# A change to a kernel

A Trainium2 kernel in raw Bass. Each change is traced through the code before it is run; then its result is given, and at the end why.

## The inputs

From the reference program:

~~~python
kernel_name = 'mk_decoder_preln_d1_seqx_r4_6592c0'
~~~

The reference program's inputs, by name, type and shape:

~~~text
x: float32 [32, 100, 256]
ctx_1024: float32 [32, 361, 256]
mask_Bx1x1xS2_if1: int32 [32, 1, 1, 361]
L0_attn_wq: float32 [1024, 256]
L0_attn_wk: float32 [1024, 256]
L0_attn_wv: float32 [1024, 256]
L0_attn_wo: float32 [256, 1024]
L0_xattn_Wq: float32 [256, 256]
L0_xattn_bq: float32 [256]
L0_xattn_Wk: float32 [256, 256]
L0_xattn_bk: float32 [256]
L0_xattn_Wv: float32 [256, 256]
L0_xattn_bv: float32 [256]
L0_xattn_Wo: float32 [256, 256]
L0_xattn_bo: float32 [256]
L0_ffn_centroids: float32 [8, 256]
L0_ffn_w1: float32 [8, 256, 1024]
L0_ffn_b1: float32 [8, 1024]
L0_ffn_w2: float32 [8, 1024, 256]
L0_ffn_b2: float32 [8, 256]
L0_ffn_gamma: float32 [8, 256]
L0_ffn_beta: float32 [8, 256]
~~~

## The kernel

This version passes the check below. Parts that the changes do not touch are left out, as marked.

~~~python
from contextlib import ExitStack
import concourse.bass as bass
from concourse import mybir
F32 = mybir.dt.float32
F32R = mybir.dt.float32r
I32 = mybir.dt.int32
U32 = mybir.dt.uint32
ALU = mybir.AluOpType
ACT = mybir.ActivationFunctionType
AX_X = mybir.AxisListType.X
B, S, D = 32, 100, 256
KD = D // 128
# ... lines 13 to 15 left out
QUAD = 4
QUADS = B // QUAD
QT_TOK = QUAD * S
GH = 4
GB = H1 // GH
# ... lines 21 to 24 left out
S2E = S2 + 1
H2, HD2 = 16, 16
KT = [121, 121, 119]
# ... lines 28 to 30 left out
E, F = 8, 1024
NF = F // 128
T = 256
TILES = (B * S + E * (T - 1)) // T
SLOTS = TILES * T
ROWW = D + 1
# ... lines 37 to 41 left out
def constants(nc, c):
    with nc.semaphore("pool_step") as pool_step, nc.Block() as block:
        @block.gpsimd
        def _(pool):
            pool.memset(c.empty[:, 0:D], 0.0).then_inc(pool_step, 1)
            pool.memset(c.empty[:, D:ROWW], NO_TOKEN).then_inc(pool_step, 1)
            pool.memset(c.ident[:], 0.0).then_inc(pool_step, 1)
            pool.memset(c.neg_ident[:], 0.0).then_inc(pool_step, 1)
            pool.memset(c.minus_half[:], -0.5).then_inc(pool_step, 1)
            pool.memset(c.ones_f[:], 1.0).then_inc(pool_step, 1)
            pool.memset(c.before[:], 1.0).then_inc(pool_step, 1)
            pool.memset(c.head_of_8[:], 1.0).then_inc(pool_step, 1)
            pool.wait_ge(pool_step, 8)
            pool.affine_select(out=c.ident[:], in_=c.ident[:], compare_op=ALU.not_equal, fill=1.0, base=0,
                               pattern=[[-1, 128]], channel_multiplier=1).then_inc(pool_step, 1)
            pool.affine_select(out=c.neg_ident[:], in_=c.neg_ident[:], compare_op=ALU.not_equal, fill=-1.0, base=0,
                               pattern=[[-1, 128]], channel_multiplier=1).then_inc(pool_step, 1)
            pool.affine_select(out=c.before[:], in_=c.before[:], compare_op=ALU.is_gt, fill=0.0, base=0,
                               pattern=[[1, S]], channel_multiplier=-1).then_inc(pool_step, 1)
            pool.affine_select(out=c.head_of_8[:], in_=c.head_of_8[:], compare_op=ALU.is_ge, fill=0.0, base=0,
                               pattern=[[-HD2, HG]], channel_multiplier=1).then_inc(pool_step, 1)
            pool.wait_ge(pool_step, 12)
            pool.affine_select(out=c.head_of_8[:], in_=c.head_of_8[:], compare_op=ALU.is_ge, fill=0.0, base=HD2 - 1,
# ... lines 65 to 72 stand in the diff
            dve.tensor_copy(c.ones_r[:], c.ones_f[:])
class Shared:
    pass
def reach(eng, semaphore, value):
    if isinstance(value, int) and value <= 0:
        return
    eng.wait_ge(semaphore, value)
def at_batch(tensor, b, cols):
    if isinstance(b, int):
        return tensor[:, b, cols]
    return tensor[:, bass.ds(b, 1), cols].rearrange("p b d -> p (b d)")
def self_attention(nc, c, x, wqkT, wvT, woT, v_dram, xs):
    with ExitStack() as ctx:
        def sb(name, shape, dt=F32):
            return ctx.enter_context(nc.sbuf_tensor(name, shape, dt))
        def psum(name, shape, dt=F32):
            return ctx.enter_context(nc.psum_tensor(name, shape, dt))
        def sem(name):
            return ctx.enter_context(nc.semaphore(name))
# ... lines 92 to 106 left out
        q_hi = sb("q_hi1", [128, 2, GH * S], F32R)
# ... lines 108 to 122 left out
        pool_passed = sem("pool_passed_a")
# ... lines 124 to 140 left out
        q_hi_ready = sem("q_hi_ready")
# ... lines 142 to 158 left out
        def pair_keys(copy, r, a):
            rows = slice(64 * a, 64 * a + 64)
            out = k_pair[rows, r % 2, 0:GH * 2 * S].rearrange("p (h g j) -> p h g j", h=GH, g=2)[:, :, a, :]
            src = k_t[rows, r // GB, GH * S * (r % GB):GH * S * (r % GB + 1)]
            return copy(out, src.rearrange("p (h j) -> p h j", h=GH))
        def bank(f):
            return ps_s[f] if f < KD else ps_t[f % 2] if f < FQ + 2 else ps_p[f % 2]
# ... lines 166 to 178 left out
        def spread(copy, f, a):
            t, dst = (f - FQ) // 2, (q_t if (f - FQ) % 2 == 0 else k_t)
            src = bank(f)[64 * a:64 * a + 64, 0:QT_TOK].rearrange("p (i s) -> p i s", s=S)
# ... lines 182 to 185 left out
        def turned_part(g, a, odd):
            src = ps_ot[64 * a:64 * a + 64, 0:4 * S].rearrange("p (g w k two) -> p g w k two", g=2, w=2, two=2)
# ... lines 188 to 193 left out
        def _(sp):
# ... lines 195 to 199 left out
            sp.dma_start(xs.rearrange("(k p) d -> p k d", p=128),
                         c.empty[:].unsqueeze(1).to_broadcast([128, SLOTS // 128, ROWW])).then_inc(c.xs_cleared, 16)
# ... lines 202 to 215 left out
        def _(act):
# ... lines 217 to 228 left out
            def leading_bits(q):
                for k in range(KD):
                    act.wait_ge(filled, q * FILLS + (k + 1))
                    act.copy(x_hi[:, k], bank(k)[:, 0:QT_TOK]).then_inc(drained_act, 1)
# ... lines 233 to 235 left out
            def round_operands(q, r):
# ... lines 237 to 239 left out
                act.copy(q_hi[:, r % 2], q_t[:, r // GB, GH * S * (r % GB):GH * S * (r % GB + 1)]
                         ).then_inc(q_hi_ready, 1)
            def quad(q, last):
# ... lines 243 to 247 left out
                for r in range(-1, ROUNDS + TAIL):
                    for f in values_in(r):
# ... lines 250 to 253 left out
                        act.copy(v_tok[0:64, i % 2, 512 * v:512 * (v + 1)], bank(f)[0:64, :]).then_inc(drained_act, 1)
# ... lines 255 to 265 left out
                    for g in in_round(r - 2)[0:1]:
# ... lines 267 to 269 left out
                        for a in range(2):
                            for odd in range(2):
                                src, hi, _ = turned_part(g, a, odd)
                                act.copy(hi, src).then_inc(ot_copied_act, 1)
# ... lines 274 to 282 left out
        def _(pool):
            pool.memset(v_ext[:, :, :, HD1:HD1 + 1], 1.0).then_inc(ones_ready, 1)
            pool.memset(k_pair[:].bitcast(F32), 0.0).then_inc(pairs_cleared, 1)
            def inverse_root(q):
                pool.wait_ge(mv_ready, q * QUAD + QUAD)
                pool.sem_inc(pool_passed, 1)
                pool.tensor_scalar(var_eps[:], mv[:, :, 1], EPS, None, ALU.add).then_inc(eps_added, 1)
# ... lines 290 to 307 left out
        def _(dve):
            def add_stats(q, i):
                dve.bn_stats(stats[:, i], at_batch(c.x, q * QUAD + i, slice(0, D))).then_inc(stats_ready, 1)
            def moments(q):
                dve.wait_ge(stats_ready, q * QUAD + QUAD)
                dve.sem_inc(dve_passed, 1)
                for i in range(QUAD):
                    dve.bn_aggr(mv[:, i], stats[:, i]).then_inc(mv_ready, 1)
            def low_bits(i):
                dve.wait_ge(w_hi_ready, i + 1)
                dve.tensor_tensor(w_lo[:, i], w_stage[:, i % 2], w_hi[:, i].bitcast(F32),
                                  ALU.subtract).then_inc(w_lo_ready, 1)
# ... lines 320 to 324 left out
            def normalize(q, i):
                dve.wait_ge(rstd_ready, q + 1)
                dve.tensor_scalar(xn[:, i], at_batch(c.x, q * QUAD + i, slice(0, D)), mv[:, i, 0:1],
                                  rstd[:, i:i + 1], ALU.subtract, ALU.mult).then_inc(xn_ready, 1)
# ... lines 329 to 335 left out
            def trailing_bits(q):
                for k in range(KD):
                    dve.wait_ge(drained_act, q * FILLS + (k + 1))
                    dve.tensor_tensor(x_lo[:, k], bank(k)[:, 0:QT_TOK], x_hi[:, k].bitcast(F32),
                                      ALU.subtract).then_inc(drained_dve, 1)
# ... lines 341 to 343 left out
            def quad(q, last):
# ... lines 345 to 356 left out
                for r in range(-1, ROUNDS + TAIL):
# ... lines 358 to 364 left out
                    for g in in_round(r - 3)[0:1]:
                        if g == 2 * GB:
                            dve.wait_ge(y_ready, q * QUAD + 2)
                        for a in range(2):
                            dve.wait_ge(ot_copied_act, q * 2 * GQ + (2 * g + 2 * a + 2))
                            for odd in range(2):
                                src, hi, lo = turned_part(g, a, odd)
                                dve.tensor_tensor(lo, src, hi.bitcast(F32), ALU.subtract).then_inc(ot_copied_dve, 1)
                    for f in values_in(r):
# ... lines 374 to 377 left out
                        dve.tensor_copy(v_tok[64:S, i % 2, 512 * v:512 * (v + 1)],
                                        bank(f)[64:S, :]).then_inc(drained_dve, 1)
                    for g in in_round(r - 2):
# ... lines 381 to 386 left out
                        dve.tensor_tensor(o_norm[:, g % 2].rearrange("p (h d) -> p h d", h=GH), o[:, :, 0:HD1],
                                          recip[:, g % 2].unsqueeze(2).to_broadcast([S, GH, HD1]),
                                          ALU.mult).then_inc(o_ready, 1)
# ... lines 390 to 394 left out
                    for g in in_round(r - 3):
                        if last_round_of_pair(r - 3):
# ... lines 397 to 399 left out
                            dve.tensor_tensor(xb, ps_y[i // 2][0:S, D * (i % 2):D * (i % 2 + 1)], xb,
                                              ALU.add).then_inc(x1_ready, 1)
# ... lines 402 to 410 left out
        def _(pe):
# ... lines 412 to 431 left out
            def quad(q, last):
# ... lines 433 to 449 left out
                for r in range(-1, ROUNDS + TAIL):
# ... lines 451 to 454 left out
                    if pair:
                        pe.wait_ge(q_hi_ready, q * ROUNDS + (r + 1))
# ... lines 457 to 520 left out
                    for g in in_round(r - 2):
                        pe.wait_ge(o_ready, q * GQ + (g + 1))
                        if g == 0:
                            reach(pe, x1_ready, q * QUAD)
# ... lines 525 to 534 left out
            quad(0, False)
            with pe.Fori(1, QUADS - 1) as q:
                quad(q, False)
# ... lines 538 to 544 stand in the diff
        def psum(name, shape, dt=F32):
            return ctx.enter_context(nc.psum_tensor(name, shape, dt))
        def sem(name):
            return ctx.enter_context(nc.semaphore(name))
# ... lines 549 to 557 left out
        bq_sb = sb("bq", [128, KD])
        bk_sb = sb("bk", [128, KD])
        bv_sb = sb("bv", [128, KD])
        bo_sb = sb("bo", [S, D])
# ... lines 562 to 564 left out
        mask_b = sb("mask_b", [B, S2E], I32)
        bias_b = sb("bias_b", [B, S2E], F32R)
        c_t = sb("c_t", [128, 2, KD, S2])
        c_hi = sb("c_hi", [128, 2, KD, S2E], F32R)
        c_lo = sb("c_lo", [128, 2, KD, S2E], F32R)
        stats = sb("stats2", [S, 6])
        mv = sb("mv2", [S, 2])
        var_eps = sb("var_eps2", [S, 1])
# ... lines 573 to 582 stand in the diff
        v_ext = sb("v_ext2", [KP, 2, 3, H2, 32])
        row_max = sb("row_max2", [S, 2, H2])
        neg_max = sb("neg_max", [HG, 2, S], F32R)
# ... lines 586 to 597 left out
        pool_passed = sem("pool_passed")
# ... lines 599 to 618 left out
        xt_filled = sem("xt_filled")
        q_filled = sem("q_filled")
        k_filled = sem("k_filled")
# ... lines 622 to 635 stand in the diff
        max_ready = sem("max2_ready")
        shifted_ready = sem("shifted2_ready")
        probs_ready = sem("probs2_ready")
# ... lines 639 to 643 left out
        ot_ready = sem("ot2_ready")
        ot_copied = sem("ot2_copied")
        y_ready = sem("y2_ready")
# ... lines 647 to 653 stand in the diff
            return b + 1 if f in (MT0, V0, V1, V2) else b + 2
        def exists(b, f):
            return not isinstance(b, int) or 0 <= fill_of(b, f) < B
        def bank(p, f):
            return ps_p[(FILLS * p + f) % 2]
        def emptied(eng, b, f):
            n = fill_of(b, f)
# ... lines 661 to 667 stand in the diff
                eng.wait_ge(mt_copied, n * 2 + (2 if f == MT1 else 1))
            else:
                eng.wait_ge(v_copied, n * 3 + {V0: 1, V1: 2, V2: 3}[f])
# ... lines 671 to 680 left out
        def more(b, ahead):
            return not isinstance(b, int) or b + ahead < B
        block = ctx.enter_context(nc.Block())
        @block.sync
        def _(sp):
            for dst, src in ((wk_st, wk), (wv_st, wv), (wq_sb, wq), (wo_sb, wo)):
                sp.dma_start(dst[:], src.rearrange("(k p) n -> p k n", p=128)).then_inc(w_loaded, 16)
            sp.dma_start(bq_sb[:], bq).then_inc(w_loaded, 16)
            sp.dma_start(bk_sb[:], bk).then_inc(w_loaded, 16)
            sp.dma_start(bv_sb[:], bv).then_inc(w_loaded, 16)
            sp.dma_start(bo_sb[:], bo.rearrange("(o n) -> o n", o=1).to_broadcast([S, D])).then_inc(w_loaded, 16)
            def context(b, p):
                reach(sp, c_lo_ready, b - 1)
                src = ctxT[row(b)].rearrange("o (k p) s -> p (o k) s", p=128) if not isinstance(b, int) else (
                    ctxT[b].rearrange("(k p) s -> p k s", p=128))
# ... lines 696 to 701 stand in the diff
            sp.dma_start(mask_b[:, 0:S2], mask).then_inc(mask_b_loaded, 16)
            sp.wait_ge(bias_ready, 1)
# ... lines 704 to 736 stand in the diff
            over_batches(sp, step)
        @block.gpsimd
        def _(pool):
            pool.memset(mask_t[:], 0).then_inc(mask_cleared, 1)
            pool.memset(mask_b[:], 1).then_inc(mask_cleared, 1)
            pool.memset(c_hi[:, :, :, S2:S2E].bitcast(F32), 0.0).then_inc(pad_ready, 1)
            pool.memset(c_lo[:, :, :, S2:S2E].bitcast(F32), 0.0).then_inc(pad_ready, 1)
            pool.wait_ge(pad_ready, 2)
            pool.memset(q2[96:98].bitcast(F32), 1.0).then_inc(pad_ready, 1)
            pool.wait_ge(pad_ready, 3)
            pool.memset(k2[96:98].bitcast(F32), 1.0).then_inc(pad_ready, 1)
# ... lines 748 to 750 left out
            pool.tensor_scalar(bias_b[:], mask_b[:], 0.0, NEG, ALU.is_equal, ALU.mult).then_inc(bias_ready, 1)
# ... lines 752 to 758 left out
            def split_context(b, p):
                pool.wait_ge(ctx_loaded[p], (b - p) * 8 + 16)
                reach(pool, v_filled, (b - 2) * 3 + 3)
                reach(pool, k_filled, (b - 2) * 2 + 2)
                pool.sem_inc(pool_passed, 1)
                pool.tensor_copy(c_hi[:, p, :, 0:S2], c_t[:, p]).then_inc(c_hi_ready, 1)
                pool.wait_ge(c_hi_ready, b + 1)
                pool.tensor_tensor(c_lo[:, p, :, 0:S2], c_t[:, p], c_hi[:, p, :, 0:S2].bitcast(F32),
                                   ALU.subtract).then_inc(c_lo_ready, 1)
            def inverse_root(b):
                pool.wait_ge(mv_ready, b + 1)
                pool.sem_inc(pool_passed, 1)
                pool.tensor_scalar(var_eps[:], mv[:, 1:2], EPS, None, ALU.add).then_inc(eps_added, 1)
                pool.wait_ge(eps_added, b + 1)
                pool.tensor_tensor(rstd[:], var_eps[:], c.minus_half[0:S, 0:1], ALU.pow).then_inc(rstd_ready, 1)
            def add_output_bias(b):
                pool.wait_ge(xn_ready, b + 1)
# ... lines 776 to 797 stand in the diff
                col = key_live[:, :, b:b + 1] if isinstance(b, int) else key_live[:, :, bass.ds(b, 1)]
                pool.tensor_copy(v_ext[:, p, :, :, HD2:HD2 + 1].rearrange("p k h o -> p k (h o)"),
# ... lines 800 to 816 stand in the diff
                    live(b + 1, 1 - p)
                    add_output_bias(b + 1)
                if more(b, 3):
# ... lines 820 to 822 left out
        def _(act):
# ... lines 824 to 826 left out
            def x_turned(b, pp):
                act.wait_ge(xt_filled, b + 1)
                reach(act, q_filled, b)
# ... lines 830 to 844 stand in the diff
                f = (V0, V1, V2)[kt]
                act.wait_ge(v_filled, b * 3 + (kt + 1))
                if kt == 0:
                    reach(act, pv_ready, (b - 2) * 4 + 4)
                n = KT[kt]
                act.copy(v_ext[0:n, pp, kt, :, 0:HD2],
                         bank(1 - pp, f)[0:n, 0:D].rearrange("p (h d) -> p h d", h=H2)).then_inc(v_copied, 1)
            def maxima(b, p, half):
                f, it = (MT0, 1 - p) if half == 0 else (MT1, p)
                act.wait_ge(mt_filled, b * 2 + (half + 1))
                reach(act, max_placed[half], b * 16)
                act.activation(neg_max[:, half], bank(it, f)[0:HG, 0:S], ACT.Copy, scale=-1.0).then_inc(mt_copied, 1)
                act.wait_ge(mt_copied, b * 2 + (half + 1))
                reach(act, shifted_ready, (b - 2) * 12 + (6 * half + 6))
                act.dma_start(q2[97:98, p, 2 * half:2 * half + 2].rearrange("p u g (a s) -> p (u g a) s", a=2).bitcast(F32),
                              neg_max[:, half].unsqueeze(1).bitcast(F32)).then_inc(max_placed[half], 16)
            def exps(b, u, kt):
                if kt == 0:
                    reach(act, pv_ready, b * 4 + (u - 1))
                i = 3 * u + kt
                act.wait_ge(shifted_ready, b * 12 + (i + 1))
                act.sem_inc(act_passed, 1)
                act.activation(probs[0:KT[kt], u % 2, kt], ps_t[i % 2][0:KT[kt], 0:4 * S], ACT.Exp,
                               scale=HD2 ** -0.5).then_inc(probs_ready, 1)
            def raw_out(b):
                act.wait_ge(pv_ready, b * 4 + 4)
                reach(act, raw_turned, b)
                act.copy(o_raw[:], ps_o[:, 0:4 * S]).then_inc(raw_copied, 1)
            def turned_out(b):
                act.wait_ge(ot_ready, b + 1)
                reach(act, y_ready, b)
                for k in range(KD):
                    ins = act.activation(o_t[:, S * k:S * (k + 1)], ps_f[:, S * k:S * (k + 1)], ACT.Identity,
                                         bias=bv_sb[:, k:k + 1])
# ... lines 879 to 891 left out
            def step(b, p):
# ... lines 893 to 920 left out
                if more(b, 1):
# ... lines 922 to 927 left out
            for half in range(2):
                act.wait_ge(max_placed[half], 16 * B)
        @block.vector
        def _(dve):
            for j, (hi, lo, st) in enumerate(((wk_hi, wk_lo, wk_st), (wv_hi, wv_lo, wv_st))):
                dve.wait_ge(w_hi_ready, j + 1)
                dve.tensor_tensor(lo[:], st[:], hi[:].bitcast(F32), ALU.subtract).then_inc(w_lo_ready, 1)
            def norm_stats(b):
                reach(dve, xn_ready, b)
                dve.bn_stats(stats[:], at_batch(c.x, b, slice(0, D))).then_inc(stats_ready, 1)
                dve.wait_ge(stats_ready, b + 1)
                dve.sem_inc(dve_passed, 1)
                dve.bn_aggr(mv[:], stats[:]).then_inc(mv_ready, 1)
            def normalize(b):
                dve.wait_ge(rstd_ready, b + 1)
                reach(dve, xt_filled, b)
                dve.tensor_scalar(xn[:], at_batch(c.x, b, slice(0, D)), mv[:, 0:1], rstd[:], ALU.subtract,
                                  ALU.mult).then_inc(xn_ready, 1)
            def keys(b, pp, g):
                dve.wait_ge(k_hi_ready, b * 2 + (g + 1))
# ... lines 948 to 953 stand in the diff
                dve.wait_ge(scores_ready, b * H2 + (h + 1))
                dve.sem_inc(dve_passed, 1)
                dve.reduce_max(row_max[:, p, h:h + 1], ps_s[h % 2][0:S, 0:S2], AX_X).then_inc(max_ready, 1)
            def maxima(b, p, first, end):
                for h in range(first, end):
                    maximum(b, p, h)
            def quotients(b):
# ... lines 961 to 964 left out
                dve.tensor_tensor(o_norm[:].rearrange("p (h d) -> p h d", h=H2), o[:, :, 0:HD2],
                                  recip[:].unsqueeze(2).to_broadcast([S, H2, HD2]), ALU.mult).then_inc(o_ready, 1)
            def residual(b):
                dve.wait_ge(y_ready, b + 1)
                dve.wait_ge(bo_added, b + 1)
                xb = at_batch(c.x, b, slice(0, D))
                dve.tensor_tensor(xb, ps_f[0:S, 0:D], xb, ALU.add).then_inc(x2_ready, 1)
            def route_stats(b):
# ... lines 973 to 975 left out
                dve.bn_stats(stats, at_batch(c.x, b, slice(0, D)))
            dve.wait_ge(w_lo_ready, 2)
            norm_stats(0)
            normalize(0)
# ... lines 980 to 988 stand in the diff
            def step(b, p):
                first = isinstance(b, int) and b == 0
                nxt = more(b, 1)
                if nxt:
                    maxima(b + 1, 1 - p, 0, 2)
                if more(b, 3):
                    norm_stats(b + 3)
                if nxt:
                    maxima(b + 1, 1 - p, 2, 4)
                if more(b, 2):
                    keys(b + 2, p, 0)
                if nxt:
                    maxima(b + 1, 1 - p, 4, 5)
# ... lines 1002 to 1008 stand in the diff
                    maxima(b + 1, 1 - p, 8, 9)
                if more(b, 3):
                    normalize(b + 3)
                if nxt:
                    maxima(b + 1, 1 - p, 9, 10)
                if not (isinstance(b, int) and b < 2):
                    route_stats(b - 2)
                if nxt:
                    maxima(b + 1, 1 - p, 10, 14)
                if not first:
                    residual(b - 1)
                if nxt:
                    maxima(b + 1, 1 - p, 14, 16)
# ... lines 1022 to 1027 left out
        def _(pe):
# ... lines 1029 to 1032 left out
            def turn_x(b, p):
                bank_free(pe, b, XT)
                pe.wait_ge(xn_ready, fill_of(b, XT) + 1)
                for k in range(KD):
                    ins = pe.transpose(bank(p, XT)[:, S * k:S * (k + 1)], xn[:, 128 * k:128 * (k + 1)],
                                       c.ident[0:S, 0:S])
                ins.then_inc(xt_filled, 1)
            def queries(b, p):
                bank_free(pe, b, Q0)
                pe.wait_ge(xt_copied, fill_of(b, Q0) + 1)
                for g in range(KD):
                    for k in range(KD):
                        ins = pe.matmul(bank(p, Q0)[:, S * g:S * (g + 1)], wq_sb[:, k, 128 * g:128 * (g + 1)],
                                        x_t[:, S * k:S * (k + 1)], start=(k == 0), stop=(k == KD - 1))
                ins.then_inc(q_filled, 1)
            def keys(b, p, g):
# ... lines 1049 to 1051 left out
                for k in range(KD):
                    cols = slice(128 * g, 128 * (g + 1))
# ... lines 1054 to 1056 left out
            def values(b, p, kt):
                f = (V0, V1, V2)[kt]
                bank_free(pe, b, f)
                rows = slice(KT0[kt], KT0[kt] + KT[kt])
# ... lines 1061 to 1064 left out
            def turn_maxima(b, p, half):
# ... lines 1066 to 1068 left out
                pe.wait_ge(max_ready, n * H2 + (HG * half + HG))
                pe.transpose(bank(p, f)[0:HG, 0:S], row_max[:, par, HG * half:HG * (half + 1)],
                             c.ident[0:S, 0:S]).then_inc(mt_filled, 1)
            def scores(b, p, h):
                if h % HG == 0:
                    pe.wait_ge(packed[p][h // HG], (b - p) * (PACKS * 8) + PACKS * 16)
# ... lines 1075 to 1078 left out
            def shifted(b, p, u, kt):
# ... lines 1080 to 1083 left out
                rows = slice(KT0[kt], KT0[kt] + n)
# ... lines 1085 to 1134 left out
            def step(b, p):
                first = isinstance(b, int) and b == 0
                nxt, next2 = more(b, 1), more(b, 2)
# ... lines 1138 to 1210 left out
    def sb(name, shape):
        return ctx.enter_context(nc.sbuf_tensor(name, shape, F32))
# ... lines 1213 to 1229 left out
def route(nc, c, centT, xs, w1, w2, gamma, beta, b1, b2, centroids):
    with ExitStack() as ctx:
        def sb(name, shape, dt=F32):
            return ctx.enter_context(nc.sbuf_tensor(name, shape, dt))
        def psum(name, shape, dt=F32):
            return ctx.enter_context(nc.psum_tensor(name, shape, dt))
        def sem(name):
            return ctx.enter_context(nc.semaphore(name))
        MAXT = (B * S + T - 1) // T
# ... lines 1239 to 1254 left out
        more = sb("more", [S, E, MAXT])
# ... lines 1256 to 1296 left out
        def _(pool):
# ... lines 1298 to 1307 left out
            for q in range(QUADS):
                cols = slice(QUAD * q, QUAD * (q + 1))
# ... lines 1310 to 1361 left out
        def _(dve):
# ... lines 1363 to 1399 left out
            src, step, k = totals, 1, 0
            while step < B:
# ... lines 1402 to 1404 left out
                src, step, k = dst, 2 * step, k + 1
# ... lines 1406 to 1427 left out
def experts(nc, c, xs, w1, w2, out):
    with ExitStack() as ctx:
        def sb(name, shape, dt=F32):
            return ctx.enter_context(nc.sbuf_tensor(name, shape, dt))
        def psum(name, shape, dt=F32):
            return ctx.enter_context(nc.psum_tensor(name, shape, dt))
        def sem(name):
            return ctx.enter_context(nc.semaphore(name))
        NH = T // 128
        HID_ACT, HID_DVE = (0, 2, 4, 6, 7), (1, 3, 5)
        rows = sb("rows", [128, 2, NH, ROWW])
# ... lines 1439 to 1459 left out
        pool_passed = sem("pool_passed4")
# ... lines 1461 to 1492 left out
        def _(sp):
            def load_rows(j, p):
                reach(sp, xf_ready, j - 1)
                reach(sp, token_ready, j - 1)
                src = xs[j * T:(j + 1) * T, :] if isinstance(j, int) else xs[bass.ds(j * T, T), :]
                sp.dma_start(rows[:, p], src.rearrange("(t r) d -> r t d", r=128)).then_inc(rows_loaded[p], 16)
# ... lines 1499 to 1508 left out
        def _(pool):
            def inverse_root(n):
                pool.wait_ge(mv_ready, n * NH + NH)
                pool.sem_inc(pool_passed, 1)
                pool.tensor_scalar(var_eps[:], mv[:, :, 1], EPS, None, ALU.add).then_inc(eps_added, 1)
                pool.wait_ge(eps_added, n + 1)
                pool.tensor_tensor(rstd[:], var_eps[:], c.minus_half[:, 0:NH], ALU.pow).then_inc(rstd_ready, 1)
            def prepare(j, p):
# ... lines 1517 to 1519 left out
                pool.tensor_tensor(xf[:, p], rows[:, p, :, 0:D], feats[:], ALU.add).then_inc(xf_ready, 1)
                inverse_root(j * 2 + 1)
            def finish(j, p):
                for t in range(NH):
                    pool.wait_ge(res_ready, NH * j + (t + 1))
                    pool.sem_inc(pool_passed, 1)
# ... lines 1526 to 1538 left out
        def _(act):
            act.wait_ge(c.tables, 16 * 5)
            def prepare(j, p):
                e = expert_of(act, c, j)
                act.wait_ge(turned, j + 1)
                act.sem_inc(act_passed, 1)
                for k in range(KD):
                    ins = act.activation(h_in[:, p, k], ps_x[:, T * k:T * (k + 1)], ACT.Identity,
                                         bias=c.bet[:, k, bass.ds(e, 1)], scale=c.gam[:, k, bass.ds(e, 1)])
# ... lines 1548 to 1551 left out
            def step(j, p, last):
                e = expert_of(act, c, j)
                for f in HID_ACT:
# ... lines 1555 to 1557 left out
                    act.sem_inc(act_passed, 1)
                    act.activation(hid[:, f], ps_h[f % 4][:, 0:T], ACT.Relu,
                                   bias=c.b1_sb[:, f, bass.ds(e, 1)]).then_inc(hid_act, 1)
# ... lines 1561 to 1564 left out
        def _(dve):
            dve.wait_ge(c.tables, 16 * 5)
            def moments(n, src):
                for t in range(NH):
                    dve.bn_stats(stats[:, t], src[:, t, 0:D]).then_inc(stats_ready, 1)
                dve.wait_ge(stats_ready, n * NH + NH)
                dve.sem_inc(dve_passed, 1)
                for t in range(NH):
                    dve.bn_aggr(mv[:, t], stats[:, t]).then_inc(mv_ready, 1)
            def normalize(n, dst, src, ready):
# ... lines 1575 to 1578 left out
                ins.then_inc(ready, 1)
# ... lines 1580 to 1583 left out
            def again(j, p):
                normalize(j * 2, feats, rows[:, p], feats_ready)
                dve.wait_ge(feats_ready, j + 1)
                dve.sem_inc(dve_passed, 1)
# ... lines 1588 to 1591 left out
            def weigh(j, p):
                e = expert_of(dve, c, j)
                reach(dve, ez_ready, j)
                dve.tensor_tensor(prod[:], feats[:], c.cen[:, bass.ds(e, 1), :].to_broadcast([128, NH, D]),
                                  ALU.mult).then_inc(prod_ready, 1)
                dve.wait_ge(prod_ready, j + 1)
                dve.tensor_reduce(z[:], prod[:], AX_X, ALU.add).then_inc(z_ready, 1)
# ... lines 1599 to 1601 left out
                dve.tensor_copy(token[:, p], rows[:, p, :, D]).then_inc(token_ready, 1)
                dve.wait_ge(ez_ready, j + 1)
                dve.tensor_scalar(ez[:], ez[:], 1.0, None, ALU.add).then_inc(alpha_step, 1)
# ... lines 1605 to 1610 left out
            def step(j, p, last):
# ... lines 1612 to 1628 left out
                for t in range(NH):
                    dve.wait_ge(y_filled, NH * j + (t + 1))
                    dve.tensor_tensor(y[:, t], ps_y[t][:, 0:D], c.b2_sb[:, bass.ds(e, 1), :].rearrange(
                        "p o d -> p (o d)"), ALU.add).then_inc(y_ready, 1)
                for t in range(NH):
                    dve.wait_ge(y_ready, NH * j + (t + 1))
                    dve.scalar_tensor_tensor(out=res[:, p, t], in0=y[:, t], scalar=alpha[:, p, t:t + 1],
                                             in1=xf[:, p, t], op0=ALU.mult, op1=ALU.add).then_inc(res_ready, 1)
            over_tiles(dve, step)
        @block.tensor
        def _(pe):
# ... lines 1640 to 1653 left out
            def step(j, p, last):
                pe.wait_ge(c.w_loaded[p], (j - p) * 16 + 32)
                pe.wait_ge(h_in_ready, j + 1)
                for f in range(NF):
                    if f >= 4:
                        copied(j, f - 4)
                    for k in range(KD):
                        ins = pe.matmul(ps_h[f % 4][:, 0:T], c.w1_sb[:, p, k, 128 * f:128 * (f + 1)], h_in[:, p, k],
                                        start=(k == 0), stop=(k == KD - 1))
                    ins.then_inc(hid_filled, 1)
                reach(pe, y_ready, NH * j)
# ... lines 1665 to 1674 left out
def build(nc, ins, out):
    c = Shared()
    with ExitStack() as ctx:
        def sb(name, shape, dt=F32):
            return ctx.enter_context(nc.sbuf_tensor(name, shape, dt))
        c.x = sb("x_all", [S, B, ROWW])
        c.ident = sb("ident", [128, 128])
        c.neg_ident = sb("neg_ident", [128, 128])
        c.ones_f = sb("ones_f", [128, 128])
        c.ones_r = sb("ones_r", [128, 128], F32R)
# ... lines 1685 to 1691 stand in the diff
        xs = nc.dram_tensor("routed_rows", (SLOTS, ROWW), F32, kind="Internal").ap()
        c.tile_expert = sb("tile_expert", [1, TILES + 1], I32)
        c.empty = sb("empty", [128, ROWW])
        c.xs_cleared = ctx.enter_context(nc.semaphore("xs_cleared"))
# ... lines 1696 to 1702 stand in the diff
            route(nc, c, ins["centT"], xs, ins["w1"], ins["w2"], ins["gamma"], ins["beta"], ins["b1"], ins["b2"],
                  ins["centroids"])
            experts(nc, c, xs, ins["w1"], ins["w2"], out.rearrange("b s d -> (b s) d"))
def kernel(**inputs):
# ... lines 1707 to 1711 left out
    lay = {
        "x": a["x"],
        "wqkT": _np.concatenate([a["L0_attn_wq"].T, a["L0_attn_wk"].T], axis=1),
        "wvT": a["L0_attn_wv"].T,
        "woT": a["L0_attn_wo"].T,
# ... lines 1717 to 1728 stand in the diff
        "centroids": a["L0_ffn_centroids"],
        "w1": a["L0_ffn_w1"],
        "w2": a["L0_ffn_w2"],
        "gamma": a["L0_ffn_gamma"].reshape(E, KD, 128).transpose(2, 1, 0),
        "beta": a["L0_ffn_beta"].reshape(E, KD, 128).transpose(2, 1, 0),
        "b1": a["L0_ffn_b1"].reshape(E, NF, 128).transpose(2, 1, 0),
# ... lines 1735 to 1737 left out
    arrays, ins = {}, {}
    for name, v in lay.items():
        v = _np.ascontiguousarray(v)
        arrays[f"in_{name}"] = v
        ins[name] = nc.dram_tensor(f"in_{name}", v.shape, _mybir.dt.from_np(v.dtype), kind="ExternalInput").ap()
    out = nc.dram_tensor("out_0", (B, S, D), F32, kind="ExternalOutput").ap()
# ... lines 1744 to 1746 left out
~~~

## The check

Each version is built for the chip and then run in the instruction-level simulator with its race detector on. The run must end, and the outputs must be finite and agree with the reference within bounds. A version can fail by a data race, a semaphore race, a deadlock, NaN or inf, wrong values, a read of memory that it has not written, or a refusal by the build. The simulator fills memory that was never written with NaN and refuses most reads of bytes that still belong to an earlier tile.

## Change 1, to the kernel above

~~~diff
--- before.py
+++ after.py
@@ -65,8 +65,6 @@
                                pattern=[[HD2, HG]], channel_multiplier=-1).then_inc(pool_step, 1)
             pool.wait_ge(pool_step, 13)
             pool.tensor_tensor(c.head_of[:], c.head_of_8[:, 0:4], c.head_of_8[:, 4:8], ALU.add).then_inc(pool_step, 1)
-            pool.wait_ge(pool_step, 14)
-            pool.tensor_tensor(c.own[:], c.head_of[:, 0:2], c.head_of[:, 2:4], ALU.add).then_inc(pool_step, 1)
         @block.vector
         def _(dve):
             dve.wait_ge(pool_step, 8)
@@ -538,7 +536,7 @@
             quad(QUADS - 1, True)
 def row(b):
     return b if isinstance(b, int) else bass.ds(b, 1)
-def cross_attention(nc, c, ctxT, mask, maskT, kb_dram, wq, wk, wv, wo, bq, bk, bv, bo):
+def cross_attention(nc, c, ctxT, mask, maskT, kb_dram, kd, qd, wq, wk, wv, wo, bq, bk, bv, bo):
     with ExitStack() as ctx:
         def sb(name, shape, dt=F32):
             return ctx.enter_context(nc.sbuf_tensor(name, shape, dt))
@@ -573,10 +571,7 @@
         rstd = sb("rstd2", [S, 1])
         xn = sb("xn2", [S, D])
         x_t = sb("x_t2", [128, KD * S])
-        q_b = sb("q_b", [128, KD, S])
-        q_hi = sb("q_hi2", [128, KD, S], F32R)
-        q_lo = sb("q_lo2", [128, KD, S])
-        q_st = sb("q_st", [128, 2, 2, KD, 2, S], F32R)
+        q_st = sb("q_st", [128, 2, 2, KD, S], F32R)
         k_st = sb("k_st", [128, 2, 2, KD, S2E], F32R)
         q2 = sb("q2", [98, 2, 4, 2, 2 * S], F32R)
         k2 = sb("k2", [98, 2, 4, 2, S2E], F32R)
@@ -622,14 +617,15 @@
         v_filled = sem("v_filled")
         mt_filled = sem("mt_filled")
         xt_copied = sem("xt_copied")
-        q_copied = sem("q_copied")
         q_hi_ready = sem("q2_hi_ready")
-        q_split = sem("q2_split")
         q_lo_ready = sem("q2_lo_ready")
         k_hi_ready = sem("k2_hi_ready")
         k_lo_ready = sem("k2_lo_ready")
         v_copied = sem("v2_copied")
         mt_copied = sem("mt_copied")
+        q_cleared = sem("q_cleared")
+        k_stored = sem("k_stored")
+        q_stored = sem("q_stored")
         packed = [[sem(f"packed{p}{half}") for half in range(2)] for p in range(2)]
         max_placed = [sem(f"max_placed{half}") for half in range(2)]
         scores_ready = sem("scores2_ready")
@@ -647,7 +643,7 @@
         x2_ready = sem("x2_ready")
         MT1, XT, K0, K1, Q0, V0, MT0, V1, V2 = range(9)
         FILLS = 9
-        PACKS = 13
+        PACKS = 5
         def fill_of(b, f):
             if f == MT1:
                 return b
@@ -661,7 +657,7 @@
             if f == XT:
                 eng.wait_ge(xt_copied, n + 1)
             elif f == Q0:
-                eng.wait_ge(q_copied, n + 1)
+                eng.wait_ge(q_lo_ready, n + 1)
             elif f in (K0, K1):
                 eng.wait_ge(k_lo_ready, n * 2 + (f - K0 + 1))
             elif f in (MT0, MT1):
@@ -696,6 +692,8 @@
                 sp.dma_start(c_t[:, p], src).then_inc(ctx_loaded[p], 16)
             context(0, 0)
             context(1, 1)
+            sp.dma_start(qd.rearrange("p t r g s -> (p t r g s)").rearrange("(r n s) -> r n s", n=16, s=S),
+                         c.empty[:, 0:S].unsqueeze(1).to_broadcast([128, 16, S])).then_inc(q_cleared, 16)
             sp.wait_ge(mask_cleared, 2)
             for kt in range(3):
                 sp.dma_start(mask_t[0:KT[kt], kt, :], maskT[KT0[kt]:KT0[kt] + KT[kt], :]).then_inc(mask_t_loaded, 16)
@@ -704,33 +702,51 @@
             sp.dma_start(kb_dram, bias_b[:].bitcast(F32)).then_inc(bias_stored, 16)
             sp.wait_ge(bias_stored, 16)
             sp.wait_ge(pad_ready, 4)
+            def store(b, p):
+                for half in range(2):
+                    reach(sp, packed[p][half], (b - p) * (PACKS * 8))
+                sp.wait_ge(k_lo_ready, b * 2 + 2)
+                sp.dma_start(kd[p].rearrange("t r n -> r t n"),
+                             k_st[:, p].rearrange("r t g n -> r t (g n)").bitcast(F32)).then_inc(k_stored, 16)
+                sp.wait_ge(q_lo_ready, b + 1)
+                for t in range(2):
+                    for a in range(2):
+                        rows = slice(64 * a, 64 * a + 64)
+                        sp.dma_start(qd[p, t, rows, :, S * a:S * (a + 1)],
+                                     q_st[rows, p, t].bitcast(F32)).then_inc(q_stored, 16)
+                sp.wait_ge(k_stored, b * 16 + 16)
+                sp.wait_ge(q_stored, b * 64 + 64)
             def pack(b, p, half):
                 ready = packed[p][half]
                 reach(sp, shifted_ready, (b - 2) * 12 + (6 * half + 6))
-                sp.wait_ge(q_lo_ready, b + 1)
-                for u in (2 * half, 2 * half + 1):
-                    rows = slice(32 * u, 32 * u + 32)
-                    for at, part in ((0, 0), (32, 0), (64, 1)):
-                        sp.dma_start(q2[at:at + 32, p, u].bitcast(F32),
-                                     q_st[rows, p, part].rearrange("p g a s -> p g (a s)").bitcast(F32)).then_inc(ready, 16)
+                us = slice(2 * half, 2 * half + 2)
+                cols = slice(2 * KD * S2E * half, 2 * KD * S2E * (half + 1))
+                keys = kd[p].rearrange("t (r u) n -> (t r) (u n)", u=4)[:, cols]
+                for at, src in ((0, keys), (64, keys[0:32])):
+                    sp.dma_start(k2[at:at + src.shape[0], p, us].rearrange("p u g n -> p (u g n)").bitcast(F32),
+                                 src).then_inc(ready, 16)
+                cols = slice(2 * KD * 2 * S * half, 2 * KD * 2 * S * (half + 1))
+                queries = qd[p].rearrange("t (r u) g s -> (t r) (u g s)", u=4)[:, cols]
+                for at, src in ((0, queries[0:32]), (32, queries)):
+                    sp.dma_start(q2[at:at + src.shape[0], p, us].rearrange("p u g s -> p (u g s)").bitcast(F32),
+                                 src).then_inc(ready, 16)
                 bias = kb_dram[row(b), :]
                 bias = bias if not isinstance(b, int) else bias.rearrange("(o n) -> o n", o=1)
-                sp.dma_start(k2[96:97, p, 2 * half:2 * half + 2].rearrange("p u g n -> p (u g) n").bitcast(F32),
+                sp.dma_start(k2[96:97, p, us].rearrange("p u g n -> p (u g) n").bitcast(F32),
                              bias.unsqueeze(1).to_broadcast([1, 4, S2E])).then_inc(ready, 16)
-                sp.wait_ge(k_lo_ready, b * 2 + 2)
-                for u in (2 * half, 2 * half + 1):
-                    rows = slice(32 * u, 32 * u + 32)
-                    for at, part in ((0, 0), (32, 1), (64, 0)):
-                        sp.dma_start(k2[at:at + 32, p, u].bitcast(F32), k_st[rows, p, part].bitcast(F32)).then_inc(ready, 16)
             def step(b, p):
                 if more(b, 4):
                     context(b + 4, p)
                 if more(b, 2):
+                    store(b + 2, p)
                     pack(b + 2, p, 0)
                     pack(b + 2, p, 1)
+            sp.wait_ge(q_cleared, 16)
+            store(0, 0)
             pack(0, 0, 0)
             pack(0, 0, 1)
             context(2, 0)
+            store(1, 1)
             pack(1, 1, 0)
             pack(1, 1, 1)
             context(3, 1)
@@ -776,22 +792,6 @@
                 pool.sem_inc(pool_passed, 1)
                 xb = at_batch(c.x, b, slice(0, D))
                 pool.tensor_tensor(xb, xb, bo_sb[:], ALU.add).then_inc(bo_added, 1)
-            def place_queries(b, p):
-                pool.wait_ge(q_copied, b + 1)
-                for half in range(2):
-                    reach(pool, packed[p][half], (b - p) * (PACKS * 8))
-                pool.sem_inc(pool_passed, 1)
-                pool.tensor_copy(q_hi[:], q_b[:]).then_inc(q_hi_ready, 1)
-                pool.wait_ge(q_hi_ready, b + 1)
-                pool.tensor_tensor(q_lo[:], q_b[:], q_hi[:].bitcast(F32), ALU.subtract).then_inc(q_split, 1)
-                pool.sem_inc(pool_passed, 1)
-                for a in range(2):
-                    pool.tensor_scalar(q_st[:, p, 0, :, a, :], q_hi[:].bitcast(F32), c.own[:, a:a + 1], None, ALU.mult)
-                pool.wait_ge(q_split, b + 1)
-                pool.sem_inc(pool_passed, 1)
-                for a in range(2):
-                    ins = pool.tensor_scalar(q_st[:, p, 1, :, a, :], q_lo[:], c.own[:, a:a + 1], None, ALU.mult)
-                ins.then_inc(q_lo_ready, 1)
             def live(b, p):
                 reach(pool, pv_ready, (b - 2) * 4 + 4)
                 pool.sem_inc(pool_passed, 1)
@@ -800,17 +800,13 @@
                                  col.to_broadcast([KP, 3, H2])).then_inc(live_ready, 1)
             inverse_root(0)
             split_context(0, 0)
-            place_queries(0, 0)
             inverse_root(1)
             split_context(1, 1)
-            place_queries(1, 1)
             live(0, 0)
             add_output_bias(0)
             inverse_root(2)
             split_context(2, 0)
             def step(b, p):
-                if more(b, 2):
-                    place_queries(b + 2, p)
                 if more(b, 3):
                     inverse_root(b + 3)
                 if more(b, 1):
@@ -830,15 +826,13 @@
                 act.copy(x_t[:], bank(pp, XT)[:, 0:KD * S]).then_inc(xt_copied, 1)
             def queries(b, pp):
                 act.wait_ge(q_filled, b + 1)
-                reach(act, q_lo_ready, b)
+                reach(act, q_stored, (b - 1) * 64)
                 for g in range(KD):
-                    ins = act.activation(q_b[:, g], bank(pp, Q0)[:, S * g:S * (g + 1)], ACT.Identity,
-                                         bias=bq_sb[:, g:g + 1])
-                ins.then_inc(q_copied, 1)
+                    act.activation(q_st[:, pp, 0, g], bank(pp, Q0)[:, S * g:S * (g + 1)], ACT.Identity,
+                                   bias=bq_sb[:, g:g + 1]).then_inc(q_hi_ready, 1)
             def keys(b, pp, g):
                 act.wait_ge(k_filled, b * 2 + (g + 1))
-                for half in range(2):
-                    reach(act, packed[pp][half], (b - pp) * (PACKS * 8))
+                reach(act, k_stored, (b - 1) * 16)
                 act.activation(k_st[:, pp, 0, g], bank(pp, K0 + g)[:, 0:S2E], ACT.Identity,
                                bias=bk_sb[:, g:g + 1]).then_inc(k_hi_ready, 1)
             def values(b, pp, kt):
@@ -948,6 +942,13 @@
                 dve.scalar_tensor_tensor(out=k_st[:, pp, 1, g], in0=bank(pp, K0 + g)[:, 0:S2E],
                                          scalar=bk_sb[:, g:g + 1], in1=k_st[:, pp, 0, g].bitcast(F32),
                                          op0=ALU.add, op1=ALU.subtract).then_inc(k_lo_ready, 1)
+            def queries(b, pp):
+                for g in range(KD):
+                    dve.wait_ge(q_hi_ready, b * 2 + (g + 1))
+                    ins = dve.scalar_tensor_tensor(out=q_st[:, pp, 1, g], in0=bank(pp, Q0)[:, S * g:S * (g + 1)],
+                                                   scalar=bq_sb[:, g:g + 1], in1=q_st[:, pp, 0, g].bitcast(F32),
+                                                   op0=ALU.add, op1=ALU.subtract)
+                ins.then_inc(q_lo_ready, 1)
             def maximum(b, p, h):
                 if h % HG == 0:
                     reach(dve, mt_filled, (b - 2) * 2 + (h // HG + 1))
@@ -980,9 +981,11 @@
             norm_stats(1)
             keys(0, 0, 0)
             keys(0, 0, 1)
+            queries(0, 0)
             normalize(1)
             keys(1, 1, 0)
             keys(1, 1, 1)
+            queries(1, 1)
             norm_stats(2)
             normalize(2)
             maxima(0, 0, 0, 16)
@@ -1002,7 +1005,11 @@
                 if more(b, 2):
                     keys(b + 2, p, 1)
                 if nxt:
-                    maxima(b + 1, 1 - p, 5, 8)
+                    maxima(b + 1, 1 - p, 5, 6)
+                if more(b, 2):
+                    queries(b + 2, p)
+                if nxt:
+                    maxima(b + 1, 1 - p, 6, 8)
                 if not first:
                     quotients(b - 1)
                 if nxt:
@@ -1685,7 +1692,6 @@
         c.before = sb("before", [S, S])
         c.head_of_8 = sb("head_of_8", [128, HG])
         c.head_of = sb("head_of", [128, 4])
-        c.own = sb("own", [128, 2])
         c.route_stats = sb("route_stats", [S, B, 6])
         c.minus_half = sb("minus_half", [128, B])
         v_dram = nc.dram_tensor("v_rows", (B, S, O1), F32, kind="Internal").ap()
@@ -1696,7 +1702,9 @@
         constants(nc, c)
         self_attention(nc, c, ins["x"], ins["wqkT"], ins["wvT"], ins["woT"], v_dram, xs)
         kb_dram = nc.dram_tensor("key_bias_rows", (B, S2E), F32, kind="Internal").ap()
-        cross_attention(nc, c, ins["contextT"], ins["mask"], ins["maskT"], kb_dram, ins["wq2T"], ins["wk2T"], ins["wv2T"],
+        kd = nc.dram_tensor("packed_keys", (2, 2, 128, KD * S2E), F32, kind="Internal").ap()
+        qd = nc.dram_tensor("packed_queries", (2, 2, 128, KD, 2 * S), F32, kind="Internal").ap()
+        cross_attention(nc, c, ins["contextT"], ins["mask"], ins["maskT"], kb_dram, kd, qd, ins["wq2T"], ins["wk2T"], ins["wv2T"],
                         ins["wo2T"], ins["bq"], ins["bk"], ins["bv"], ins["bo"])
         with ExitStack() as late:
             expert_buffers(nc, c, late)
@@ -1717,12 +1725,12 @@
         "contextT": a["ctx_1024"].transpose(0, 2, 1),
         "mask": a["mask_Bx1x1xS2_if1"].reshape(B, S2),
         "maskT": a["mask_Bx1x1xS2_if1"].reshape(B, S2).T,
-        "wq2T": a["L0_xattn_Wq"].T,
-        "wk2T": a["L0_xattn_Wk"].T,
+        "wq2T": a["L0_xattn_Wq"].T.reshape(D, 2, 4, 2, 16).transpose(0, 1, 3, 4, 2).reshape(D, D),
+        "wk2T": a["L0_xattn_Wk"].T.reshape(D, 2, 4, 2, 16).transpose(0, 1, 3, 4, 2).reshape(D, D),
         "wv2T": a["L0_xattn_Wv"].T.reshape(D, 2, 4, 32).transpose(0, 2, 1, 3).reshape(D, D),
         "wo2T": a["L0_xattn_Wo"].T.reshape(2, 4, 32, D).transpose(1, 0, 2, 3).reshape(D, D),
-        "bq": a["L0_xattn_bq"].reshape(KD, 128).T,
-        "bk": a["L0_xattn_bk"].reshape(KD, 128).T,
+        "bq": a["L0_xattn_bq"].reshape(2, 4, 2, 16).transpose(0, 2, 3, 1).reshape(KD, 128).T,
+        "bk": a["L0_xattn_bk"].reshape(2, 4, 2, 16).transpose(0, 2, 3, 1).reshape(KD, 128).T,
         "bv": a["L0_xattn_bv"].reshape(2, 4, 32).transpose(1, 0, 2).reshape(KD, 128).T,
         "bo": a["L0_xattn_bo"],
         "centT": a["L0_ffn_centroids"].T,
~~~

### Trace

1. The diff, hunk by hunk.
 - `constants`: the `c.own` step is removed (`pool_step` ends at 14).
 - `cross_attention` signature: DRAM tensors `kd` and `qd` are added.
 - Buffers: `q_b`, `q_hi`, `q_lo` go; `q_st` becomes `[128, 2, 2, KD, S]`.
 - Semaphores: `q_copied`, `q_split` go; `q_cleared`, `k_stored`, `q_stored` come; `PACKS` goes from 13 to 5.
 - `emptied`: Q0 now waits on `q_lo_ready`.
 - sync: a clearing DMA of `qd`, a new `store`, a rewritten `pack`.
 - gpsimd: `place_queries` removed with its calls.
 - scalar: `queries` writes `q_st` hi from PSUM bank Q0, one `q_hi_ready` per g; `keys` waits on `k_stored`.
 - vector: a new `queries` writes `q_st` lo, reading bank Q0; calls are added in the prologue and in `step`.
 - `build`: `c.own` removed, `kd` and `qd` made.
 - `kernel`: wq, wk, bq, bk columns permuted.

2. The permutation. `reshape(D, 2, 4, 2, 16).transpose(0, 1, 3, 4, 2)` takes old column 128g + 32u + 16a + j to 128g + 64a + 4j + u. The biases use (0, 2, 3, 1) in the same order. So partition r' = 64a + 4j + u, and rows `64 * a` to `64 * a + 64` are exactly one a. `"t (r u) n -> (t r) (u n)"` with u=4 gives r = 16a + j, which is the old row within the 32-row block. It closes: the dot products keep the old pairing.

3. Packing positions. Old keys: hi at 0, lo at 32, hi at 64. New: `(0, keys)` is 64 rows, t=0 at 0–31 and t=1 at 32–63; `(64, keys[0:32])` is hi. Old queries: hi, hi, lo. New: `queries[0:32]` at 0, then 64 rows at 32, hi at 32–63 and lo at 64–95. `cols` for half h covers u = 2h and 2h+1, each KD*S2E or KD*2*S wide, equal to `us` of `k2` and `q2`. Row 96 still gets the bias. Shapes agree.

4. Zeros in `qd`. Are the off-head columns written before the first read? `qd` holds 2·2·128·2·200 = 204800 elements; the clear view is 128 × 16 × 100 = 204800. The source `c.empty[:, 0:S]` lies in columns 0:256, set to 0.0. `sp.wait_ge(q_cleared, 16)` precedes `store(0, 0)`, and each store writes only `S * a:S * (a + 1)` on rows of that a. Closed.

5. Counts in `pack`. Keys 2, queries 2, bias 1: 5 DMAs, 80 per pack, and `PACKS*16` is 80. For b=2, p=0, `store` waits for 2·40 = 80, one earlier pack per half. For b=31, p=1: 30·40 = 1200 = 15 packs. This orders the reads of `kd[p]` and `qd[p]` before the overwrite. PE's printed wait `(b - p) * (PACKS * 8) + PACKS * 16` follows. Packs still wait on `shifted_ready` before overwriting `q2` and `k2`.

6. `q_stored` and `k_stored`. A store adds 4·16 = 64 and 16, and SP waits for both totals at its end, so a later store cannot fill an earlier count. The Trainium skill's DMA page warns against two flights sharing one semaphore at an intermediate threshold; here every wait is at the full total of the stores it counts. ACT `queries` of b=2 waits for (2-1)·64 = 64: store(0) complete, slot 0 free. Keys b=2 waits for 16. At b=0 and 1 `reach` skips, and the slots are fresh. DVE writes of lo follow ACT's hi through `q_hi_ready`. Closed.

7. Deadlock? SP `store(0, 0)` needs `k_lo_ready` 2 and `q_lo_ready` 1; DVE runs `keys(0,0,0)`, `keys(0,0,1)`, `queries(0,0)` before anything dependent on packs. In `step`, DVE runs `queries(b + 2, p)` before heads 6 and 7 of b+1. The next fill in Q0's bank is MT0, since `bank` is `(FILLS * p + f) % 2` and Q0=4, V0=5, MT0=6; that needs heads 0–7 of the maxima, which DVE reaches after the queries. PE's exact placement of the Q0 fill among the scores is left out, so only the printed part is shown free of a cycle.

8. Operand legality. DVE's `scalar_tensor_tensor` takes `in0` from PSUM, the scalar and `in1` from SBUF: one PSUM tensor input, as permitted. Output is 4-byte SBUF. ACT's write to F32R `q_st` is SBUF. The arithmetic is (q + bias) − hi, the low part. Legal.

9. Bank Q0, two readers. ACT: `act.activation(q_st[:, pp, 0, g], bank(pp, Q0)[:, S * g:S * (g + 1)]...).then_inc(q_hi_ready, 1)`. DVE: `dve.wait_ge(q_hi_ready, b * 2 + (g + 1))` then `in0=bank(pp, Q0)[:, S * g:S * (g + 1)]`. For b=0: ACT g=0 reads columns 0–99 and raises `q_hi_ready` to 1. DVE g=0 is released and reads columns 0–99, partitions 0–127. ACT g=1 has no wait before it and reads columns 100–199 of the same bank, partitions 0–127. Does anything order ACT g=1 against DVE g=0? DVE waits for 1, not 2, and ACT waits for nothing from DVE between the two g. So no.

10. Does a read beside a read matter? The Trainium skill's PSUM page states that two engines on one bank × quadrant at once collide, reads against reads included, even at disjoint columns, and the chip does not arbitrate. Here all four quadrants are shared. Compare `keys`: `bank(pp, K0 + g)` changes bank with g, so DVE on K0 and ACT on K1 are apart. `leading_bits` also uses `bank(k)` per k. In `turned_part`, DVE waits `2 * g + 2 * a + 2`, for both odd halves of partitions 64a, while ACT moves to the other 64 partitions. The split of v uses 0:64 and 64:S. The new query split has neither separation.

11. Do the two really meet? In the prologue DVE has finished `keys(0, 0, 1)` and may sit at `q_hi_ready` 1. ACT's g=1 follows g=0 directly, so overlap is natural. When DVE arrives late, with the count already 2, they miss, but nothing enforces it.

12. The remaining release. `emptied` for Q0 waits on `q_lo_ready` n+1, raised by the last DVE op. That op waited for both ACT reads, and the DVE queue is in order, so PE's refill follows both readers. Closed.

13. Weighing: layout, counts, DRAM ordering and slot reuse close. The one open place is step 9, ACT g=1 and DVE g=0 on one PSUM bank with no edge, present for every batch. The forecast is a PSUM bank conflict, first at batch 0; the doubt left is whether the detector reports two reads.

Verdict before the run: it fails with a data race (chance of passing: 24 in 100).

### Result

The version failed with a data race.

~~~text
PsumBankConflict: PSUM bank conflict (core 0): DVE READ(psb_p0) and the earlier Activation READ(psb_p0) both use PSUM bank 0, partitions 0-31, and nothing orders them: the earlier instruction is Activation instruction #863 and engine DVE is only synchronized with Activation instructions through #862.
Prior Instruction I-4170 : ACT Activation out=[dt.float32r@q_st_set+100:[[800, 128], [1, 100]]] in=[dt.float32@psb_p0_set+100:[[512, 128], [1, 100]], dt.float32@bq_set+1:[[2, 128], [1, 1]], 1, 0] func=ActivationFunctionType.Identity  update:S[q2_hi_ready]++1
Current Instruction I-4953 : DVE TensorScalarPtr wait:S[q2_hi_ready]>=1 out=[dt.float32r@q_st_set+200:[[800, 128], [1, 100]]] in=[dt.float32@psb_p0_set:[[512, 128], [1, 100]], dt.float32@bq_set:[[2, 128], [1, 1]], dt.float32@q_st_set:[[800, 128], [1, 100]]] op0=AluOpType.add reverse0=False op1=AluOpType.subtract reverse1=False apply_transpose=False is_tensor_scalar_addr=False is_scalar_tensor_tensor=True is_tensor_tensor_scan=False negate_second_output=False 
~~~

## Trying a fix

Step 9 found it. Activation #863 is the g = 1 read, `psb_p0_set+100`. The DVE g = 0 read carries `q2_hi_ready]>=1`, which synchronizes it only through #862. `queries` must wait for both counts; `keys` needs no repair because its bank changes with g.

~~~diff
--- before.py
+++ after.py
@@ -945,5 +945,5 @@
             def queries(b, pp):
                 for g in range(KD):
-                    dve.wait_ge(q_hi_ready, b * 2 + (g + 1))
+                    dve.wait_ge(q_hi_ready, b * 2 + KD)
                     ins = dve.scalar_tensor_tensor(out=q_st[:, pp, 1, g], in0=bank(pp, Q0)[:, S * g:S * (g + 1)],
                                                    scalar=bq_sb[:, g:g + 1], in1=q_st[:, pp, 0, g].bitcast(F32),
~~~

KD is 2, so batch b waits for 2b + 2, the exact total after its second Activation read. Both DVE reads then follow both Activation reads. Activation needs nothing from DVE between its two increments, so the higher count adds no cycle, and PE still refills after `q_lo_ready`. No space changes. The remaining risk is a fault hidden behind batch 0: fill order in left-out PE lines, or DRAM packing that has not yet run to its values. Chance of passing: 80 in 100.

The patched version passed the check.

The run confirms that `b * 2 + KD` in DVE `queries` removes the reported conflict, and that neither hidden risk named in the forecast shows in the simulator; the patched version was not run on a chip. The patch cures the fault: the second ACT read is now ordered before both DVE reads. It gives up the overlap of DVE g = 0 with ACT g = 1, which the bank forbids.

## Why change 1 failed

The deciding rule is the Trainium skill's PSUM page: two engines on one bank × quadrant at once collide, reads against reads included, whichever columns they touch. Before the change ACT alone read bank Q0 after its fill, into `q_b`, and Pool made the split in SBUF. A chip would be harmed when the reads overlap: the page gives `PSUM_COLLISION`, status 1004 and mostly wrong read data. This kernel on a chip was not run.

The trace in hindsight. The forecast was right. Step 9 decided it, and step 10 supplied the read-against-read rule. The 204800 elements, the 80 per pack, the 1200 for b=31 and the 64 awaited at b=2 all recount. Step 7 rested on left-out lines, as it says. The result settles step 13's doubt: the detector does report two reads. It settles nothing by itself about deadlock or layout; the patched version, which keeps those parts and passes, does so for the simulator.

To carry over. When a second engine is made to read a PSUM bank that another engine reads in pieces, check that its wait covers the first engine's last access to that bank and quadrant, not only the piece it needs, or that the first engine's later accesses wait for the second's, even if both only read and the columns differ.
